# A change to a kernel

A Trainium2 kernel in raw Bass. Each change is traced through the code before it is run; then its result is given, and at the end why.

## The inputs

From the reference program:

~~~python
kernel_name = 'mk_decoder_postln_d2_seqx_r8_2ffb65'
~~~

The reference program's inputs, by name, type and shape:

~~~text
x: float32 [2, 256, 512]
ctx_4096: float32 [2, 512, 512]
mask_1x1xSxS2_ff0: float32 [1, 1, 256, 512]
L0_attn_wq: float32 [4096, 512]
L0_attn_wk: float32 [1024, 512]
L0_attn_wv: float32 [1024, 512]
L0_attn_wo: float32 [512, 4096]
L0_xattn_x1_scale: float32 [1]
L0_xattn_x1_zp: float32 [1]
L0_xattn_x2_scale: float32 [1]
L0_xattn_x2_zp: float32 [1]
L0_ffn_W_res: float32 [16, 512]
L0_ffn_W_pre: float32 [4, 512]
L0_ffn_W_post: float32 [4, 512]
L0_ffn_H_res_base: float32 [4, 4]
L0_ffn_H_pre_base: float32 [4]
L0_ffn_H_post_base: float32 [4]
L0_ffn_gate: float32 [1]
L0_ffn_W_branch: float32 [128, 128]
L1_attn_Wq: float32 [4096, 512]
L1_attn_Wk: float32 [1024, 512]
L1_attn_Wv: float32 [1024, 512]
L1_attn_Wo: float32 [512, 4096]
L1_attn_Wg: float32 [4096, 512]
L1_attn_Win: float32 [32, 512]
L1_attn_dt_bias: float32 [32]
L1_attn_A_log_bias: float32 [32]
L1_attn_gnorm_w: float32 [128]
L1_xattn_Wq: float32 [4096, 512]
L1_xattn_Wk: float32 [1024, 512]
L1_xattn_Wv: float32 [1024, 512]
L1_xattn_Wo: float32 [512, 4096]
L1_xattn_q_norm_w: float32 [128]
L1_xattn_k_norm_w: float32 [128]
L1_ffn_weight: float32 [512, 512]
L1_ffn_bias: float32 [512]
L1_ffn_lora_A: float32 [3, 16, 512]
L1_ffn_lora_B: float32 [3, 512, 16]
L1_ffn_lora_start_indices: int32 [4]
~~~

## The kernel

This version passes the check below. Parts that the changes do not touch are left out, as marked.

~~~python
from contextlib import ExitStack
import math
import concourse.bass as bass
from concourse import mybir
F32 = mybir.dt.float32
F32R = mybir.dt.float32r
BF16 = mybir.dt.bfloat16
I32 = mybir.dt.int32
ALU = mybir.AluOpType
ACT = mybir.ActivationFunctionType
AX = mybir.AxisListType
P = 128
B, L, D = 2, 256, 512
T = B * L
NT = T // P
KC = D // P
C = 512
CT = C // P
HD = 128
NG, GH = 8, 4
STEPS = GH * B
# ... lines 22 to 25 left out
SINK_BLOCK = 10
TAU = 0.1
STREAMS = 4
LORA, RANK = 3, 16
ROUND = 12582912.0
def decoder_kernel(nc, a, out):
    sems = {}
    with ExitStack() as ctx:
        address = {}
        def sb(name, shape, dt=F32):
            address[name] = -(-nc.sbuf_base // 32) * 32
            return ctx.enter_context(nc.sbuf_tensor(name, shape, dt))
        def over(name, shape, host, skip=0):
            return nc.alloc_sbuf_tensor_at(name, shape, F32R, offset=address[host] + skip)
        def sem(name):
            if name not in sems:
                sems[name] = ctx.enter_context(nc.semaphore(name))
            return sems[name]
        def due(value):
            return not isinstance(value, int) or value > 0
        x = sb("x", [P, NT, D])
        xT = sb("xT", [P, KC, T])
        wq = [sb(f"wq{i}", [P, KC, GH * HD]) for i in range(2)]
        wkv = [sb(f"wkv{i}", [P, KC, 2 * HD]) for i in range(2)]
        wo = [sb(f"wo{i}", [P, GH, D]) for i in range(2)]
        wg = [sb(f"wg{i}", [P, KC, GH * HD]) for i in range(2)]
        qT = [sb(f"qT{i}", [P, GH, T]) for i in range(2)]
        kT = [sb(f"kT{i}", [P, B * C]) for i in range(2)]
        v = [sb(f"v{i}", [P, B * CT, HD]) for i in range(2)]
        attT = [sb(f"attT{i}", [P, GH, T]) for i in range(2)]
        tmp = [sb(f"tmp{i}", [P, T]) for i in range(8)]
# ... lines 57 to 59 left out
        ident = sb("ident", [P, P])
# ... lines 61 to 66 left out
        rsum = [sb(f"rsum{i}", [P, 8]) for i in range(2)]
# ... lines 68 to 70 left out
        half = sb("half", [P, NT])
        bank = [ctx.enter_context(nc.psum_tensor(f"bank{i}", [P, 512], F32)) for i in range(8)]
        q2 = sb("q2", [P, B * CT, D])
        quant = sb("quant", [P, 6])
        wmix = sb("wmix", [P, KC, 24])
# ... lines 76 to 94 left out
        dvec = sb("dvec", [P, 4])
        yss = [sb(f"yss{i}", [P, 3, GH]) for i in range(2)]
        amask = sb("amask", [P, 2, C])
        kss = sb("kss", [P, 3, B * CT])
        qss = [sb(f"qss{i}", [P, 2, GH, NT]) for i in range(2)]
        loraA = sb("loraA", [P, KC, LORA * RANK])
        loraB = sb("loraB", [LORA * RANK + 1, D])
        low = sb("low", [64, T])
        starts = sb("starts", [LORA * RANK, 4], I32)
        lim = sb("lim", [LORA * RANK, 2])
# ... lines 105 to 110 stand in the diff
            with engine.Fori(1, count // 2) as i:
                for p in range(2):
                    body(2 * i + p, p)
        def piped_groups(engine, body):
            for g in range(2):
                body(g, g, False)
            with engine.Fori(1, NG // 2 - 1) as i:
                for p in range(2):
                    body(2 * i + p, p, False)
            for g in range(NG - 2, NG):
                body(g, g % 2, g == NG - 1)
        def rope_psum_copies(eng, l, g, j, src):
# ... lines 123 to 127 left out
            eng.activation(tmp[2 + j % 2][64:128, :], src[0:64, :], ACT.Copy).then_inc(sem(f"{l}_unproj"), 1)
# ... lines 129 to 134 left out
        def rope_sum(eng, l, g, j, dst):
# ... lines 136 to 140 left out
            eng.tensor_tensor(dst, tmp[j % 2][:, :], tmp[4 + j % 2][:, :],
                              ALU.add).then_inc(sem(f"{l}_rope"), 1)
# ... lines 143 to 146 left out
        def product(eng, dst, lhs, rhs, start, stop):
            (a_high, a_low), (b_high, b_low) = lhs, rhs
            eng.matmul(dst, a_high, b_high, start=start, stop=False)
            eng.matmul(dst, a_low, b_high, start=False, stop=False)
            return eng.matmul(dst, a_high, b_low, start=False, stop=stop)
        def split(pool, high, low, t, ready):
# ... lines 153 to 155 left out
            last.then_inc(sem("split"), 1)
            pool.wait_ge(sem("split"), ready - 1)
            for c in range(t.shape[1]):
                last = pool.tensor_tensor(low[:, c, :], t[:, c, :], high[:, c, :].bitcast(F32), ALU.subtract)
            last.then_inc(sem("split"), 1)
        def project_split(eng, dst, w, cols, rhs, done):
            for c in range(KC):
                last = product(eng, dst, (w[0][:, c, cols], w[1][:, c, cols]), (rhs[0][c][:, :], rhs[1][c][:, :]),
                               c == 0, c == KC - 1)
            last.then_inc(sem(done), 1)
        def out_split(eng, l, dst, t, heads, w):
            cols = slice(t * P, (t + 1) * P)
            for h in heads:
                last = product(eng, dst[:, :], (att_high[:, h, cols], att_low[:, h, cols]),
                               (w[0][:, h, :], w[1][:, h, :]), h == 0, h == GH - 1)
            if heads[-1] == GH - 1:
                last.then_inc(sem(f"{l}_out"), 1)
        def residual_add(eng, l, g, t, src):
            eng.wait_ge(sem(f"{l}_out"), 4 * g + t + 1)
            if due(4 * (g - 1) + t + 1):
                eng.wait_ge(sem(f"{l}_added"), 4 * (g - 1) + t + 1)
            eng.tensor_tensor(x[:, t, :], x[:, t, :], src[:, :], ALU.add).then_inc(sem(f"{l}_added"), 1)
        OUT_BANKS = [3, 4, 1, 0]
# ... lines 179 to 185 left out
        att_low = over("att_low", [P, GH, T], "attT1")
        wq_high = [over(f"wq_high{i}", [P, KC, GH * HD], f"wg{i}") for i in range(2)]
        wq_low = [over(f"wq_low{i}", [P, KC, GH * HD], f"wq{i}") for i in range(2)]
        wo_low = [over(f"wo_low{i}", [P, GH, D], f"wo{i}") for i in range(2)]
# ... lines 190 to 204 left out
                pe.wait_ge(sem("split"), l0_wk_ready(n))
# ... lines 206 to 221 left out
                    pe.wait_ge(sem("split"), 6 * n)
# ... lines 223 to 257 left out
                        pe.wait_ge(sem("att_low"), 8 * g + s - 1)
# ... lines 259 to 293 left out
                pe.wait_ge(sem("split"), l0_wo_ready(g, last))
                pe.wait_ge(sem("l0_scaled"), 8 * g + 8)
                pe.wait_ge(sem("att_low"), 8 * g + 6)
# ... lines 297 to 299 left out
                pe.wait_ge(sem("att_low"), 8 * g + 8)
# ... lines 301 to 312 left out
        def l0_scalar(act):
# ... lines 314 to 319 left out
            def body(g, p, last):
# ... lines 321 to 329 left out
                def turned(s):
                    act.wait_ge(sem("l0_turn"), 8 * g + s + 1)
                    if due(8 * g + s - 1):
                        act.wait_ge(sem("l0_value"), 8 * g + s - 1)
                    act.activation(probT[s % 2][:, :, :].rearrange("p a b -> p (a b)")[:, 0:3 * P],
                                   bank[5 + s % 2][:, 0:3 * P], ACT.Copy).then_inc(sem("l0_turned"), 1)
                def headed(s):
                    h, b = s // B, s % B
                    act.wait_ge(sem("l0_value"), 8 * g + s + 1)
                    act.activation(att_high[:, h, b * L:(b + 1) * L], bank[7 if s % 2 == 0 else 2][:, 0:L],
                                   ACT.Copy).then_inc(sem("l0_headed"), 1)
# ... lines 341 to 374 left out
            for c in range(KC):
                act.activation(wq_high[0][:, c, :], wq[0][:, c, :], ACT.Copy).then_inc(sem("high_part"), 1)
# ... lines 377 to 381 left out
        def l0_gpsimd(pool):
# ... lines 383 to 388 left out
            def body(g, p, last):
# ... lines 390 to 416 left out
        def l0_vector(dve):
            def body(g, p, last):
                def maxima(s):
# ... lines 420 to 425 left out
                    for n, (at, to) in enumerate(((0, P), (P, 3 * P))):
                        done = dve.tensor_reduce(rmax[s % 2][:, n:n + 1], logit[s % 2][:, 0, at:to], AX.X,
                                                 ALU.max, negate=True)
# ... lines 429 to 436 stand in the diff
                    done.then_inc(sem("l0_norm"), 1)
                def rest(s):
                    h, b = s // B, s % B
                    dve.wait_ge(sem("l0_headed"), 8 * g + s + 1)
                    at = (slice(None), h, slice(b * L, (b + 1) * L))
                    dve.tensor_tensor(att_low[at], bank[7 if s % 2 == 0 else 2][:, 0:L],
                                      att_high[at].bitcast(F32), ALU.subtract).then_inc(sem("att_low"), 1)
                def pair(step, h):
                    step(B * h)
                    step(B * h + 1)
# ... lines 447 to 504 left out
        def sums_and_stats(dve, n, add, done, before):
            for t in range(NT + 1):
                if t < NT:
                    add(t)
                if t:
                    dve.wait_ge(sem(done), before + t)
                    dve.bn_stats(stat[:, t - 1, :], x[:, t - 1, :]).then_inc(sem("ln_stat"), 1)
# ... lines 512 to 523 left out
            pool.wait_ge(sem("half"), 1)
# ... lines 525 to 539 left out
        def ln_scalar(act, n, high=None):
# ... lines 541 to 546 left out
        def fake_quant(eng, t, k, done, seen=0):
# ... lines 548 to 562 left out
            def add(t):
                dve.wait_ge(sem("cross"), t + 1)
                dve.tensor_tensor(x[:, t, :], x[:, t, :], bank[OUT_BANKS[t]][:, :], ALU.add)\
                   .then_inc(sem("cross_added"), 1)
# ... lines 567 to 599 left out
        def step(dve, ins):
            tally[0] += 1
            ins.then_inc(sem("vector_step"), 1)
            dve.wait_ge(sem("vector_step"), tally[0])
# ... lines 604 to 874 left out
                sp.wait_ge(sem("l1_gate"), 4 * g)
# ... lines 876 to 910 left out
                    last.then_inc(sem("l1_gate"), 1)
                def scores(b):
                    for n, (kt, qt) in enumerate(((0, 0), (0, 1), (1, 1))):
                        if due(6 * g + 3 * (b - 1) + n + 1):
                            pe.wait_ge(sem("l1_w"), 6 * g + 3 * (b - 1) + n + 1)
                        pe.matmul(bank[3 + n][:, :], kT[p][:, b * L + kt * P:b * L + (kt + 1) * P],
                                  qT[p][:, :, b * L + qt * P:b * L + (qt + 1) * P], start=True, stop=True)\
                          .then_inc(sem("l1_score"), 1)
# ... lines 919 to 935 left out
                    pe.wait_ge(sem("att_low"), L1_ATT + 4 * g + n)
# ... lines 937 to 941 left out
                    pe.wait_ge(sem("att_low"), L1_ATT + 4 * g + t + 1)
                    out_split(pe, "l1", bank[L1_OUT[t]], t, [0, 1, 2, 3], (l1_wo_high, wo_low[0]))
                pe.wait_ge(sem("split"), L0_SPLIT + 4 * g + 2)
# ... lines 945 to 948 left out
                pe.wait_ge(sem("att_low"), L1_ATT + 4 * g)
# ... lines 950 to 954 left out
                pe.wait_ge(sem("split"), L0_SPLIT + 4 * g + 3)
# ... lines 956 to 961 left out
                pe.wait_ge(sem("split"), L0_SPLIT + 4 * g + 4)
# ... lines 963 to 1008 left out
                def squares(n):
                    act.wait_ge(sem("l1_y"), 4 * g + n + 1)
                    if due(4 * g + n - 1):
                        act.wait_ge(sem("l1_yrms"), 4 * g + n - 1)
                    for h in range(GH):
                        last = act.activation(ysq[:, n % 2, h * P:(h + 1) * P], bank[6 + n % 2][:, h * P:(h + 1) * P],
                                              ACT.Square, accum_out=yss[n % 2][:, 0, h:h + 1])
                    last.then_inc(sem("l1_ysq"), 1)
                def headed(n):
                    act.wait_ge(sem("l1_zturn"), 4 * g + n + 1)
                    if due(4 * g):
                        act.wait_ge(sem("l1_out"), 4 * g)
                    act.activation(att_high[:, :, n * P:(n + 1) * P],
                                   bank[2][:, :].rearrange("p (h t) -> p h t", h=GH), ACT.Copy,
                                   scale=dvec[:, 0:1]).then_inc(sem("l1_headed"), 1)
# ... lines 1024 to 1105 left out
                    dve.wait_ge(sem("l1_gate"), 4 * g + t + 1)
# ... lines 1107 to 1138 left out
                       .then_inc(sem("att_low"), 1)
# ... lines 1140 to 1201 left out
        def kv_tensor(pe):
            def body(g, p):
# ... lines 1204 to 1231 left out
        X_SPLIT = L0_SPLIT + 4 * NG - 1
        X_LOW = (STEPS + NT) * NG
        wo_high = over("wo_high", [P, GH, D], "q2", KC * T * 4)
        def raw_keys(p, half_):
            return tmp[4 * p + half_]
        def x_load_keys(sp, g, p):
            if due(2 * (g - 1)):
                sp.wait_ge(sem("x_kturn"), 2 * (g - 1))
            for half_ in range(2):
                sp.dma_start(raw_keys(p, half_)[:, :],
                             a["kv_keys"][bass.ds(g, 1)][:, :, half_ * 512:(half_ + 1) * 512].rearrange("a p n -> (a p) n"))\
                  .then_inc(sem(f"x_keys{p}"), 16)
            if due(4 * (g - 1)):
                sp.wait_ge(sem("x_proj"), 4 * (g - 1))
            sp.dma_start(wq[p][:, :, :], weights_of("x_wq", g))\
              .then_inc(sem(f"x_wq{p}"), 16)
        def x_load_values(sp, g, p):
            if due(8 * (g - 1)):
                sp.wait_ge(sem("x_value"), 8 * (g - 1))
            sp.dma_start(flat(v[p]), a["kv_values"][bass.ds(g, 1)].rearrange("a p n -> (a p) n")).then_inc(sem(f"x_values{p}"), 16)
        def x_load_outputs(sp, g, p):
# ... lines 1253 to 1313 stand in the diff
                                                    prob[s % 2][:, c, (2 * half_ + kt) * P:(2 * half_ + kt + 1) * P],
# ... lines 1315 to 1404 stand in the diff
                        act.wait_ge(sem("x_turn"), 16 * g + 2 * (s - 1))
                    for c in range(2):
                        last = act.activation(prob[s % 2][:, c, :], logit[s % 2][:, c, :], ACT.Exp,
                                              bias=rmax[s % 2][:, c:c + 1], accum_out=rsum[s % 2][:, c:c + 1])
                    last.then_inc(sem("x_exp"), 1)
                def turned(s):
                    if due(8 * g + s - 1):
                        act.wait_ge(sem("x_value"), 8 * g + s - 1)
                    for half_ in range(2):
                        act.wait_ge(sem("x_turn"), 16 * g + 2 * s + half_ + 1)
# ... lines 1415 to 1513 stand in the diff
                    for c in range(2):
                        dve.wait_ge(sem("x_score"), 16 * g + 2 * s + c + 1)
                        dve.scalar_tensor_tensor(logit[s % 2][:, c, :], bank[3 + c][:, :],
                                                 qss[p][:, 1, h, 2 * b + c:2 * b + c + 1], amask[:, c, :],
                                                 ALU.mult, ALU.add).then_inc(sem("x_scaled"), 1)
                    dve.wait_ge(sem("x_scaled"), 16 * g + 2 * s + 2)
                    dve.tensor_reduce(rmax[s % 2][:, 0:2], logit[s % 2][:, :, :], AX.X, ALU.max, negate=True)\
# ... lines 1521 to 1575 stand in the diff
            for c in range(KC):
                pe.wait_ge(sem("ln_xT"), NT * 5)
                last = pe.matmul(bank[7][0:NR, :], loraA[:, c, :], xT[:, c, :], start=(c == 0), stop=(c == KC - 1))
            last.then_inc(sem("lora"), 1)
            for t in range(NT):
                dst = bank[OUT_BANKS[t]]
                for c in range(KC):
                    pe.matmul(dst[:, :], xT[:, c, t * P:(t + 1) * P], wq[0][:, c, :], start=(c == 0), stop=False)
                pe.wait_ge(sem("low"), 2)
                pe.matmul(dst[:, :], low[0:NR + 1, t * P:(t + 1) * P], loraB[:, :], start=False, stop=True)\
# ... lines 1586 to 1594 left out
        def ffn_vector(dve):
            dve.wait_ge(sem("lora"), 1)
            dve.wait_ge(sem("low_ones"), 1)
            for b in range(B):
                dve.tensor_scalar(low[0:NR, b * L:(b + 1) * L], bank[7][0:NR, b * L:(b + 1) * L],
                                  sel[:, b:b + 1], None, ALU.mult).then_inc(sem("low"), 1)
            def add(t):
                dve.wait_ge(sem("ffn"), t + 1)
                dve.tensor_tensor(x[:, t, :], x[:, t, :], bank[OUT_BANKS[t]][:, :], ALU.add)\
                   .then_inc(sem("ffn_added"), 1)
# ... lines 1605 to 1607 left out
        def _(sp):
# ... lines 1609 to 1616 left out
            for dst, name in ((quant[:, 0:4], "quant"), (base[:, :], "base"), (gate[:, 0:1], "gate")):
                sp.dma_start(dst, a[name].broadcast_to([P, dst.shape[1]])).then_inc(sem("ld_small"), 16)
# ... lines 1619 to 1647 left out
            l1_load_ahead(sp, 1, 1)
            with nc.sync.Fori(1, NG // 2) as i:
                for p in range(2):
# ... lines 1651 to 1656 stand in the diff
            for g in range(2):
                x_load_values(sp, g, g)
# ... lines 1659 to 1665 stand in the diff
                    x_load_values(sp, 2 * i + p, p)
                    x_load_outputs(sp, 2 * i + p, p)
            sp.wait_ge(sem("x_proj"), 4 * (NG - 1))
            sp.dma_start(wq[0][:, :, :], a["ffn_w"]).then_inc(sem("ld_ffn"), 16)
            for dst, name in ((loraA[:, :, :], "loraA"), (loraB[:, :], "loraB"), (lim[:, :], "lim")):
                sp.dma_start(dst, a[name]).then_inc(sem("ld_ffn"), 16)
            sp.dma_start(starts[:, :], a["starts"].broadcast_to([LORA * RANK, 4])).then_inc(sem("ld_ffn"), 16)
# ... lines 1673 to 1677 left out
        def _(act):
# ... lines 1679 to 1682 left out
            sink_scalar(act)
            l1_high_first(act)
# ... lines 1685 to 1690 stand in the diff
        @block.gpsimd
        def _(pool):
            pool.memset(half[:, :], -0.5).then_inc(sem("half"), 1)
# ... lines 1694 to 1703 left out
            pool.memset(low[:, :], 1.0).then_inc(sem("low_ones"), 1)
# ... lines 1705 to 1725 left out
        def _(dve):
# ... lines 1727 to 1730 left out
            mix_vector(dve)
            ln_vector(dve, 2)
# ... lines 1733 to 1738 stand in the diff
            ffn_select(dve)
            ln_vector(dve, 4)
            ffn_vector(dve)
            ln_vector(dve, 5)
def kernel(**inputs):
# ... lines 1744 to 1762 left out
    first = np.where(rows[:P, None] >= 107, key[None, :P], f32(1.0))
# ... lines 1764 to 1818 left out
~~~

## The check

Each version is built for the chip and then run in the instruction-level simulator with its race detector on. The run must end, and the outputs must be finite and agree with the reference within bounds. A version can fail by a data race, a semaphore race, a deadlock, NaN or inf, wrong values, a read of memory that it has not written, or a refusal by the build. The simulator fills memory that was never written with NaN and refuses most reads of bytes that still belong to an earlier tile. The race detector takes semaphore waits and drains, with what follows from them, as order. Queue order serves between TensorE's matmuls and transposes, except in the row-tile case below; on another engine it does not order a compute instruction's write after an earlier compute instruction's read, whatever the distance. It also counts as data races, when nothing orders them, two engines on one PSUM bank and 32-partition quadrant, reads included; two matmuls from different row tiles of one tiling mode into one bank and quadrant; and two Pool instructions in which different Q7 cores both read or both write the same 16 partitions, the cores being counted from each operand's start partition. A wait on an engine's compute instruction covers its earlier compute instructions. Most reads of SBUF or PSUM bytes last written under another tensor's name are refused, padding included.

## Change 1, to the kernel above

~~~diff
--- before.py
+++ after.py
@@ -105,6 +105,7 @@
         sel = sb("sel", [LORA * RANK, 16])
         sig = [sb(f"sig{i}", [P, GH * HD]) for i in range(2)]
         ysq = sb("ysq", [P, 2, GH * HD], BF16)
+        klow0 = sb("klow0", [P, B * C])
         def groups(engine, body, count=NG):
             for g in range(2):
                 body(g, g)
@@ -429,8 +430,8 @@
                     done.then_inc(sem("l0_max"), 1)
                 def normalise(s):
                     dve.wait_ge(sem("l0_exp"), 8 * g + s + 1)
-                    dve.reciprocal(rsum[s % 2][:, 2:4], rsum[s % 2][:, 0:2]).then_inc(sem("l0_recip"), 1)
-                    dve.wait_ge(sem("l0_recip"), 8 * g + s + 1)
+                    dve.reciprocal(rsum[s % 2][:, 2:4], rsum[s % 2][:, 0:2]).then_inc(sem("recip"), 1)
+                    dve.wait_ge(sem("recip"), 8 * g + s + 1)
                     for n, (at, to) in enumerate(((0, P), (P, 3 * P))):
                         done = dve.tensor_scalar(prob[s % 2][:, 0, at:to], prob[s % 2][:, 0, at:to],
                                                  rsum[s % 2][:, 2 + n:3 + n], None, ALU.mult)
@@ -1253,61 +1254,76 @@
             if due(4 * (g - 1)):
                 sp.wait_ge(sem("x_out"), 4 * (g - 1))
             sp.dma_start(wo[p][:, :, :], weights_of("x_wo", g)).then_inc(sem(f"x_wo{p}"), 16)
-        def x_wo_ready(g, last_group=False):
-            return X_SPLIT + 4 * g + (4 if last_group else 6)
-        def x_wq_ready(n):
-            return X_SPLIT + (2 if isinstance(n, int) and n == 0 else 4 * n)
+        VALUE_BANKS = [2, 7]
+        q_high = [over(f"q_high{i}", [P, GH, T], f"qT{i}") for i in range(2)]
+        q_low = [[over(f"q_low{i}{h}", [P, T], host, at) for h, (host, at) in enumerate(homes)]
+                 for i, homes in enumerate(((("wkv0", 0), ("wkv0", T * 4), ("wkv1", 0), ("wkv1", T * 4)),
+                                            (("tmp6", 0), ("tmp7", 0), ("sig0", 0), ("sig1", 0))))]
+        k_high = [over(f"k_high{i}", [P, B * C], f"kT{i}") for i in range(2)]
+        k_low = [over("k_low0", [P, B * C], "klow0"), over("k_low1", [P, B * C], "wmix")]
+        def high_chunk(act, done, high, t, c):
+            act.activation(high[:, c, :], t[:, c, :], ACT.Copy).then_inc(sem(done), 1)
+        def low_chunk(pool, done, high, low, t, c):
+            pool.tensor_tensor(low[:, c, :], t[:, c, :], high[:, c, :].bitcast(F32), ALU.subtract)\
+                .then_inc(sem(done), 1)
+        def x_wo_chunk(g, c, last_group):
+            return KC * (2 * g + (0 if last_group else 1)) + c + 1
+        def x_wq_chunk(m, c):
+            return c + 1 if isinstance(m, int) and m == 1 else KC * (2 * m - 2) + c + 1
+        def x_step(p, s):
+            return (p, s // GH, s % GH) if s >= 0 else (1 - p, 1, STEPS + s - GH)
         def x_tensor(pe):
-            def query(n, p, h):
+            def query(m, p, h, freed):
                 if h == 0:
-                    pe.wait_ge(sem("split"), x_wq_ready(n))
-                if h < 2:
-                    if due(4 * (n - 1) + 3 + h):
-                        pe.wait_ge(sem("x_qmean"), 4 * (n - 1) + 3 + h)
-                    if due(4 * (n - 2) + 3 + h):
-                        pe.wait_ge(sem("x_added"), 4 * (n - 2) + 3 + h)
-                else:
-                    if due(4 * n + h - 1):
-                        pe.wait_ge(sem("x_qmean"), 4 * n + h - 1)
-                project_split(pe, bank[(h + 1) % 2][:, :], (wq_high[p], wq_low[p]),
+                    if isinstance(m, int) and m == 0:
+                        pe.wait_ge(sem("split"), X_SPLIT + 2)
+                    else:
+                        pe.wait_ge(sem("x_split"), x_wq_chunk(m, KC - 1))
+                if freed:
+                    pe.wait_ge(sem(freed[0]), freed[1])
+                project_split(pe, bank[h % 2][:, :], (wq_high[p], wq_low[p]),
                               slice(h * HD, (h + 1) * HD), x_xT, "x_proj")
-            def query_sums(n, p, h):
-                pe.wait_ge(sem("x_q"), 4 * n + h + 1)
+            def query_sums(m, h):
+                pe.wait_ge(sem("x_q"), 2 * (4 * m + h) + 2)
+                if due(4 * m + h - 1):
+                    pe.wait_ge(sem("x_qmean"), 4 * m + h - 1)
                 for t in range(NT):
-                    last = pe.matmul(bank[(h + 1) % 2][:, t:t + 1], tmp[2 + h % 2][:, t * P:(t + 1) * P],
+                    last = pe.matmul(bank[VALUE_BANKS[h % 2]][:, L + t:L + t + 1], tmp[2 + h % 2][:, t * P:(t + 1) * P],
                                      ones[:, 0:1], start=True, stop=True)
                 last.then_inc(sem("x_qss"), 1)
-            def turn_keys(n, p):
-                for half_ in range(2):
-                    pe.wait_ge(sem("x_kn"), 2 * n + half_ + 1)
-                    pe.wait_ge(sem("x_turned"), 16 * n)
-                    for t in range(4):
-                        last = pe.transpose(bank[5 + half_][:, t * P:(t + 1) * P],
-                                            raw_keys(p, half_)[:, t * P:(t + 1) * P], ident[:, :])
-                    last.then_inc(sem("x_kturn"), 1)
+            def turn_keys(m, p, half_, turned):
+                pe.wait_ge(sem("x_kn"), 2 * m + half_ + 1)
+                if turned is not None:
+                    pe.wait_ge(sem("x_turned"), turned)
+                for t in range(4):
+                    last = pe.transpose(bank[5 + half_][:, t * P:(t + 1) * P],
+                                        raw_keys(p, half_)[:, t * P:(t + 1) * P], ident[:, :])
+                last.then_inc(sem("x_kturn"), 1)
             def body(g, p, last_group):
-                n, turn = g + 1, 8 * (g - p) + 16
-                def ahead(step, *h):
-                    if not last_group:
-                        step(n, 1 - p, *h)
+                n = g + 1
+                first = isinstance(g, int) and g == 0
                 def scores(s):
-                    h, b = s // B, s % B
-                    if s == 0:
-                        if due(4 * (g - 1) + 2):
-                            pe.wait_ge(sem("x_added"), 4 * (g - 1) + 2)
-                        pe.wait_ge(sem("x_q"), 4 * g + 4)
-                        pe.wait_ge(sem("x_k"), 2 * g + 2)
+                    b, h = s // GH, s % GH
+                    if b == 0:
+                        pe.wait_ge(sem("x_qlow"), 4 * g + h + 1)
+                    if h == 0:
+                        pe.wait_ge(sem("x_klow"), 2 * g + b + 1)
+                    keys_ = slice(b * C, (b + 1) * C)
                     for c in range(2):
-                        if due(16 * g + 2 * (s - 1) + c + 1):
-                            pe.wait_ge(sem("x_scaled"), 16 * g + 2 * (s - 1) + c + 1)
-                        pe.matmul(bank[3 + c][:, :], qT[p][:, h, b * L + c * P:b * L + (c + 1) * P],
-                                  kT[p][:, b * C:(b + 1) * C], start=True, stop=True)\
-                          .then_inc(sem("x_score"), 1)
+                        if due(16 * g + 2 * s + c - 1):
+                            pe.wait_ge(sem("x_scaled"), 16 * g + 2 * s + c - 1)
+                        rows_ = slice(b * L + c * P, b * L + (c + 1) * P)
+                        product(pe, bank[3 + c][:, :], (q_high[p][:, h, rows_], q_low[p][h][:, rows_]),
+                                (k_high[p][:, keys_], k_low[p][:, keys_]), True, True).then_inc(sem("x_score"), 1)
                 def turn_probs(s):
                     pe.wait_ge(sem("x_norm"), 8 * g + s + 1)
                     for half_ in range(2):
-                        if due(16 * g + 2 * (s - 1) + half_ + 1):
-                            pe.wait_ge(sem("x_turned"), 16 * g + 2 * (s - 1) + half_ + 1)
+                        if due(16 * g + 2 * s + half_ - 1):
+                            pe.wait_ge(sem("x_turned"), 16 * g + 2 * s + half_ - 1)
+                        if s == 6 and half_ == 0 and not last_group:
+                            pe.wait_ge(sem("x_klow"), 2 * n + 1)
+                        if s == -1 and half_ == 1:
+                            pe.wait_ge(sem("x_klow"), 2 * g + 2)
                         for kt in range(2):
                             for c in range(2):
                                 last = pe.transpose(bank[5 + half_][:, kt * L + c * P:kt * L + (c + 1) * P],
@@ -1315,90 +1331,96 @@
                                                     ident[:, :])
                         last.then_inc(sem("x_turn"), 1)
                 def values(s):
-                    b = s % B
+                    at, b, h = x_step(p, s)
+                    if s == 0:
+                        pe.wait_ge(sem(f"x_values{p}"), 8 * (g - p) + 16)
                     if due(X_LOW + 8 * g + s - 1):
                         pe.wait_ge(sem("att_low"), X_LOW + 8 * g + s - 1)
                     for kt in range(CT):
                         if kt % 2 == 0:
                             pe.wait_ge(sem("x_turned"), 16 * g + 2 * s + kt // 2 + 1)
-                        last = pe.matmul(bank[VALUE_BANKS[s % 2]][:, 0:L], v[p][:, b * CT + kt, :],
+                        last = pe.matmul(bank[VALUE_BANKS[s % 2]][:, 0:L], v[at][:, b * CT + kt, :],
                                          probT[s % 2][:, kt, :], start=(kt == 0), stop=(kt == CT - 1))
                     last.then_inc(sem("x_value"), 1)
-                scores(0)
-                ahead(query, 0)
-                scores(1)
-                ahead(query_sums, 0)
-                ahead(query, 1)
-                scores(2)
-                turn_probs(0)
-                ahead(query_sums, 1)
-                pe.wait_ge(sem(f"x_values{p}"), turn)
-                for s in range(3, STEPS):
+                def out_early(t):
+                    pe.wait_ge(sem("x_split"), x_wo_chunk(g, KC - 1, last_group))
+                    pe.wait_ge(sem("att_low"), X_LOW + 8 * g + 4)
+                    if last_group:
+                        pe.wait_ge(sem("x_added"), 4 * g + t - 1)
+                    else:
+                        pe.wait_ge(sem("x_qlow"), 4 * n + t + 1)
+                    out_split(pe, "x", bank[t % 2], t, [0, 1, 2, 3], (wo_high, wo_low[p]))
+                def out_late(t):
+                    pe.wait_ge(sem("att_low"), X_LOW + 8 * g)
+                    pe.wait_ge(sem("x_qlow"), 4 * g + t + 1)
+                    out_split(pe, "x", bank[t % 2], t, [0, 1, 2, 3], (wo_high, wo_low[1 - p]))
+                for s in range(STEPS):
                     scores(s)
-                    turn_probs(s - 2)
-                    values(s - 3)
-                ahead(query, 2)
-                turn_probs(6)
-                values(5)
-                ahead(query_sums, 2)
-                ahead(query, 3)
-                turn_probs(7)
-                values(6)
-                ahead(query_sums, 3)
-                ahead(turn_keys)
-                w = (wo_high, wo_low[p])
-                pe.wait_ge(sem("split"), x_wo_ready(g, last_group))
-                pe.wait_ge(sem("x_scaled"), 16 * g + 16)
-                pe.wait_ge(sem("att_low"), X_LOW + 8 * g + 6)
-                out_split(pe, "x", bank[3], 0, [0, 1, 2], w)
-                values(7)
-                out_split(pe, "x", bank[4], 1, [0, 1, 2], w)
-                pe.wait_ge(sem("att_low"), X_LOW + 8 * g + 8)
-                out_split(pe, "x", bank[3], 0, [3], w)
-                out_split(pe, "x", bank[4], 1, [3], w)
+                    if s or not first:
+                        turn_probs(s - 1)
+                    if s in (1, 2):
+                        query_sums(g, s + 1)
+                    if s in (5, 6) and not last_group:
+                        query_sums(n, s - 5)
+                    if s < 2:
+                        query(g, p, s + 2, ("x_qlow", s + 1) if first else ("x_added", 4 * g - 3 + s))
+                    elif s < 4:
+                        if not first:
+                            out_late(s)
+                    elif s < 6:
+                        if not last_group:
+                            query(n, 1 - p, s - 4, ("x_qlow", s - 1) if first else ("x_added", 4 * g - 5 + s))
+                    else:
+                        out_early(s - 6)
+                        if not last_group:
+                            turn_keys(n, 1 - p, s - 6, 16 * g + 2 * (s - 1) + s - 5)
+                    if s or not first:
+                        values(s - 1)
                 if last_group:
-                    if due(4 * g):
-                        pe.wait_ge(sem("x_added"), 4 * g)
-                for t in (2, 3):
-                    if not last_group:
-                        pe.wait_ge(sem("x_qmean"), 4 * n + t + 1)
-                    out_split(pe, "x", bank[OUT_BANKS[t]], t, [0, 1, 2, 3], w)
-            for h in (0, 2):
-                query(0, 0, h)
-                query(0, 0, h + 1)
-                query_sums(0, 0, h)
-                query_sums(0, 0, h + 1)
-            turn_keys(0, 0)
+                    w = (wo_high, wo_low[p])
+                    turn_probs(7)
+                    pe.wait_ge(sem("x_scaled"), 16 * g + 16)
+                    pe.wait_ge(sem("att_low"), X_LOW + 8 * g + 7)
+                    out_split(pe, "x", bank[3], 2, [0, 1, 2], w)
+                    values(7)
+                    out_split(pe, "x", bank[4], 3, [0, 1, 2], w)
+                    pe.wait_ge(sem("att_low"), X_LOW + 8 * g + 8)
+                    out_split(pe, "x", bank[3], 2, [3], w)
+                    out_split(pe, "x", bank[4], 3, [3], w)
+            for h in range(2):
+                query(0, 0, h, None)
+            for half_ in range(2):
+                turn_keys(0, 0, half_, None)
+            for h in range(2):
+                query_sums(0, h)
             piped_groups(nc.tensor, body)
-        VALUE_BANKS = [2, 7]
+        def x_squares(act, m, p, half_):
+            if half_ == 0:
+                act.wait_ge(sem(f"x_keys{p}"), 16 * (m - p) + 32)
+            for t in range(half_ * CT, (half_ + 1) * CT):
+                last = act.activation(ysq[:, half_, t % CT * P:(t % CT + 1) * P],
+                                      raw_keys(p, half_)[:, t % CT * P:(t % CT + 1) * P], ACT.Square,
+                                      accum_out=kss[:, 0, t:t + 1])
+            last.then_inc(sem("x_ksq"), 1)
+        def x_scalar_first(act):
+            for half_ in range(2):
+                x_squares(act, 0, 0, half_)
         def x_scalar(act):
-            def squares(n, p):
-                if due(16 * (n - p) + 32):
-                    act.wait_ge(sem(f"x_keys{p}"), 16 * (n - p) + 32)
-                for t in range(B * CT):
-                    last = act.activation(ysq[:, t // CT, t % CT * P:(t % CT + 1) * P],
-                                          raw_keys(p, t // CT)[:, t % CT * P:(t % CT + 1) * P], ACT.Square,
-                                          accum_out=kss[:, 0, t:t + 1])
-                last.then_inc(sem("x_ksq"), 1)
-            def query(n, p, h):
-                act.wait_ge(sem("x_proj"), 4 * n + h + 1)
-                if due(4 * n + h - 1):
-                    act.wait_ge(sem("x_qss"), 4 * n + h - 1)
-                if h == 0:
-                    if due(16 * (n - 1)):
-                        act.wait_ge(sem("x_score"), 16 * (n - 1))
-                act.activation(tmp[2 + h % 2][:, :], bank[(h + 1) % 2][:, :], ACT.Square)
-                act.activation(qT[p][:, h, :], bank[(h + 1) % 2][:, :], ACT.Copy).then_inc(sem("x_q"), 1)
-            def keys_out(n, p):
-                for half_ in range(2):
-                    act.wait_ge(sem("x_kturn"), 2 * n + half_ + 1)
-                    act.activation(kT[p][:, half_ * C:(half_ + 1) * C], bank[5 + half_][:, :], ACT.Copy,
-                                   scale=dvec[:, 3:4]).then_inc(sem("x_k"), 1)
+            def query(m, p, h):
+                act.wait_ge(sem("x_proj"), 4 * m + h + 1)
+                if due(16 * (m - 1)):
+                    act.wait_ge(sem("x_score"), 16 * (m - 1))
+                act.activation(q_high[p][:, h, :], bank[h % 2][:, :], ACT.Copy).then_inc(sem("x_q"), 1)
+                if due(4 * m + h - 1):
+                    act.wait_ge(sem("x_qss"), 4 * m + h - 1)
+                act.activation(tmp[2 + h % 2][:, :], bank[h % 2][:, :], ACT.Square).then_inc(sem("x_q"), 1)
+            def keys_out(m, p, half_):
+                act.wait_ge(sem("x_kturn"), 2 * m + half_ + 1)
+                act.activation(k_high[p][:, half_ * C:(half_ + 1) * C], bank[5 + half_][:, :], ACT.Copy,
+                               scale=dvec[:, 3:4]).then_inc(sem("x_k"), 1)
             def body(g, p, last_group):
                 n = g + 1
-                def ahead(step, *h):
-                    if not last_group:
-                        step(n, 1 - p, *h)
+                first = isinstance(g, int) and g == 0
                 def exps(s):
                     act.wait_ge(sem("x_max"), 8 * g + s + 1)
                     if due(16 * g + 2 * (s - 1)):
@@ -1415,99 +1437,131 @@
                         act.activation(probT[s % 2][:, 2 * half_:2 * half_ + 2, :].rearrange("p a b -> p (a b)"),
                                        bank[5 + half_][:, :], ACT.Copy).then_inc(sem("x_turned"), 1)
                 def headed(s):
-                    h, b = s // B, s % B
-                    if s == 0:
-                        if due(4 * g):
-                            act.wait_ge(sem("x_out"), 4 * g)
+                    at, b, h = x_step(p, s)
+                    if s >= 0 and h == 0:
+                        if due(4 * g - 2 + 2 * b):
+                            act.wait_ge(sem("x_out"), 4 * g - 2 + 2 * b)
                     act.wait_ge(sem("x_value"), 8 * g + s + 1)
                     act.activation(att_high[:, h, b * L:(b + 1) * L], bank[VALUE_BANKS[s % 2]][:, 0:L],
                                    ACT.Copy).then_inc(sem("x_headed"), 1)
-                exps(0)
-                ahead(query, 0)
-                ahead(squares)
-                exps(1)
-                ahead(query, 1)
-                turned(0)
-                exps(2)
-                for s in range(3, STEPS):
-                    turned(s - 2)
+                def out_weights(chunks):
+                    act.wait_ge(sem(f"x_wo{p}"), 8 * (g - p) + 16)
+                    if due(4 * g):
+                        act.wait_ge(sem("x_out"), 4 * g)
+                    for c in chunks:
+                        high_chunk(act, "x_high", wo_high, wo[p], c)
+                def query_weights(m, pm, chunks):
+                    act.wait_ge(sem(f"x_wq{pm}"), 8 * (m - pm) + 16)
+                    if due(4 * (m - 1)):
+                        act.wait_ge(sem("x_proj"), 4 * (m - 1))
+                    for c in chunks:
+                        high_chunk(act, "x_high", wq_high[pm], wq[pm], c)
+                more = not isinstance(g, int) or g < NG - 2
+                for s in range(STEPS):
+                    if s or not first:
+                        turned(s - 1)
                     exps(s)
-                    headed(s - 3)
-                ahead(query, 2)
-                turned(6)
-                headed(5)
-                ahead(query, 3)
-                turned(7)
-                headed(6)
-                ahead(keys_out)
-                headed(7)
+                    if first and s in (1, 2):
+                        if s == 1:
+                            act.wait_ge(sem("l1_gate"), 4 * NG)
+                        query_weights(1, 1, (2 * s - 2, 2 * s - 1))
+                    if s == 4:
+                        out_weights((0, 1, 2))
+                    if s == 5:
+                        out_weights((3,))
+                    if s in (6, 7) and more:
+                        query_weights(g + 2, p, (2 * s - 12, 2 * s - 11))
+                    if s < 2:
+                        query(g, p, s + 2)
+                    if s in (4, 5) and not last_group:
+                        query(n, 1 - p, s - 4)
+                    if s in (2, 3) and not last_group:
+                        x_squares(act, n, 1 - p, s - 2)
+                    if s in (6, 7) and not last_group:
+                        keys_out(n, 1 - p, s - 6)
+                    if s or not first:
+                        headed(s - 1)
+                if last_group:
+                    turned(7)
+                    headed(7)
             query(0, 0, 0)
-            squares(0, 0)
-            for h in range(1, GH):
-                query(0, 0, h)
-            keys_out(0, 0)
+            query(0, 0, 1)
+            for half_ in range(2):
+                keys_out(0, 0, half_)
             piped_groups(nc.scalar, body)
         def x_gpsimd_first(pool):
             pool.wait_ge(sem("high_part"), L1_HIGH + 2 + KC + 3 * (NG - 1) + 2)
             low_weights(pool, "split", wq_high[0], wq_low[0], wq[0])
+            x_key_pow(pool, 0)
+        def x_key_pow(pool, m):
+            pool.wait_ge(sem("x_kmean"), m + 1)
+            mean, rms = (kss[:, k, :].rearrange("p (b t) -> p b t", b=B) for k in (1, 2))
+            pool.tensor_tensor(rms, mean, half[:, :].unsqueeze(1).broadcast_to([P, B, CT]), ALU.pow)\
+                .then_inc(sem("x_krms"), 1)
         def x_gpsimd(pool):
-            def key_pow(n):
-                pool.wait_ge(sem("x_kmean"), n + 1)
-                mean, rms = (kss[:, k, :].rearrange("p (b t) -> p b t", b=B) for k in (1, 2))
-                pool.tensor_tensor(rms, mean, half[:, :].unsqueeze(1).broadcast_to([P, B, CT]), ALU.pow)\
-                    .then_inc(sem("x_krms"), 1)
-            def query_pow(n, p, h):
-                pool.wait_ge(sem("x_qmean"), 4 * n + h + 1)
+            def query_pow(m, p, h):
+                pool.wait_ge(sem("x_qmean"), 4 * m + h + 1)
                 pool.tensor_tensor(qss[p][:, 1, h, :], qss[p][:, 0, h, :], half[:, :], ALU.pow)\
                     .then_inc(sem("x_qrms"), 1)
             def body(g, p, last_group):
+                def out_weights(chunks):
+                    for c in chunks:
+                        pool.wait_ge(sem("x_high"), x_wo_chunk(g, c, last_group))
+                        low_chunk(pool, "x_split", wo_high, wo_low[p], wo[p], c)
+                def query_weights(m, pm, chunks):
+                    for c in chunks:
+                        pool.wait_ge(sem("x_high"), x_wq_chunk(m, c))
+                        low_chunk(pool, "x_split", wq_high[pm], wq_low[pm], wq[pm], c)
+                first = isinstance(g, int) and g == 0
+                query_pow(g, p, 2)
+                if first:
+                    query_weights(1, 1, (0, 1))
+                query_pow(g, p, 3)
+                if first:
+                    query_weights(1, 1, (2, 3))
                 if not last_group:
-                    key_pow(g + 1)
-                pool.wait_ge(sem(f"x_wo{p}"), 8 * (g - p) + 16)
-                if due(4 * g):
-                    pool.wait_ge(sem("x_out"), 4 * g)
-                split(pool, wo_high, wo_low[p], wo[p], x_wo_ready(g, last_group))
+                    x_key_pow(pool, g + 1)
+                out_weights((0, 1, 2))
                 if not last_group:
                     query_pow(g + 1, 1 - p, 0)
+                out_weights((3,))
+                if not last_group:
                     query_pow(g + 1, 1 - p, 1)
                 if not isinstance(g, int) or g < NG - 2:
-                    if due(8 * (g - p) + 32):
-                        pool.wait_ge(sem(f"x_wq{p}"), 8 * (g - p) + 32)
-                    split(pool, wq_high[p], wq_low[p], wq[p], x_wq_ready(g + 2))
-                if not last_group:
-                    query_pow(g + 1, 1 - p, 2)
-                    query_pow(g + 1, 1 - p, 3)
-            key_pow(0)
+                    query_weights(g + 2, p, (0, 1, 2, 3))
             query_pow(0, 0, 0)
             query_pow(0, 0, 1)
-            pool.wait_ge(sem("x_wq1"), 16)
-            pool.wait_ge(sem("l1_gate"), 4 * NG)
-            split(pool, wq_high[1], wq_low[1], wq[1], x_wq_ready(1))
-            query_pow(0, 0, 2)
-            query_pow(0, 0, 3)
             piped_groups(nc.gpsimd, body)
+        def x_key_mean(dve, m):
+            dve.wait_ge(sem("x_ksq"), 2 * m + 2)
+            dve.tensor_scalar(kss[:, 1, :], kss[:, 0, :], 1.0 / HD, 1e-5, ALU.mult, ALU.add)\
+               .then_inc(sem("x_kmean"), 1)
         def x_vector(dve):
-            def key_mean(n, p):
-                dve.wait_ge(sem("x_ksq"), n + 1)
-                dve.tensor_scalar(kss[:, 1, :], kss[:, 0, :], 1.0 / HD, 1e-5, ALU.mult, ALU.add)\
-                   .then_inc(sem("x_kmean"), 1)
-            def norm_keys(n, p):
-                dve.wait_ge(sem("x_krms"), n + 1)
+            def norm_keys(m, p):
+                dve.wait_ge(sem("x_krms"), m + 1)
                 for half_ in range(2):
                     k = raw_keys(p, half_)[:, :].rearrange("p (t c) -> p t c", t=CT)
                     rms = kss[:, 2, half_ * CT:(half_ + 1) * CT].unsqueeze(2).broadcast_to([P, CT, HD])
                     dve.tensor_tensor(k, k, rms, ALU.mult).then_inc(sem("x_kn"), 1)
-            def query_mean(n, p, h):
-                dve.wait_ge(sem("x_qss"), 4 * n + h + 1)
-                dve.tensor_scalar(qss[p][:, 0, h, :], bank[(h + 1) % 2][:, 0:NT], HD * 1e-5, None, ALU.add)\
+            def keys_rest(m, p, half_):
+                dve.wait_ge(sem("x_k"), 2 * m + half_ + 1)
+                at = (slice(None), slice(half_ * C, (half_ + 1) * C))
+                dve.scalar_tensor_tensor(k_low[p][at], bank[5 + half_][:, :], dvec[:, 3:4],
+                                         k_high[p][at].bitcast(F32), ALU.mult, ALU.subtract)\
+                   .then_inc(sem("x_klow"), 1)
+            def query_rest(m, p, h):
+                dve.wait_ge(sem("x_q"), 2 * (4 * m + h) + 1)
+                dve.tensor_tensor(q_low[p][h][:, :], bank[h % 2][:, :], q_high[p][:, h, :].bitcast(F32),
+                                  ALU.subtract).then_inc(sem("x_qlow"), 1)
+            def query_mean(m, p, h):
+                dve.wait_ge(sem("x_qss"), 4 * m + h + 1)
+                dve.tensor_scalar(qss[p][:, 0, h, :], bank[VALUE_BANKS[h % 2]][:, L:L + NT], HD * 1e-5, None, ALU.add)\
                    .then_inc(sem("x_qmean"), 1)
             def body(g, p, last_group):
                 n = g + 1
-                def ahead(step, *h):
-                    if not last_group:
-                        step(n, 1 - p, *h)
+                first = isinstance(g, int) and g == 0
                 def logits(s):
-                    h, b = s // B, s % B
+                    b, h = s // GH, s % GH
                     dve.wait_ge(sem("x_qrms"), 4 * g + h + 1)
                     if due(8 * g + s - 1):
                         dve.wait_ge(sem("x_exp"), 8 * g + s - 1)
@@ -1521,55 +1575,61 @@
                        .then_inc(sem("x_max"), 1)
                 def normalise(s):
                     dve.wait_ge(sem("x_exp"), 8 * g + s + 1)
-                    dve.reciprocal(rsum[s % 2][:, 2:4], rsum[s % 2][:, 0:2]).then_inc(sem("x_recip"), 1)
-                    dve.wait_ge(sem("x_recip"), 8 * g + s + 1)
+                    dve.reciprocal(rsum[s % 2][:, 2:4], rsum[s % 2][:, 0:2]).then_inc(sem("recip"), 1)
+                    dve.wait_ge(sem("recip"), STEPS * NG + 8 * g + s + 1)
                     for c in range(2):
                         last = dve.tensor_scalar(prob[s % 2][:, c, :], prob[s % 2][:, c, :],
                                                  rsum[s % 2][:, 2 + c:3 + c], None, ALU.mult)
                     last.then_inc(sem("x_norm"), 1)
                 def low(s):
-                    h, b = s // B, s % B
+                    at, b, h = x_step(p, s)
                     dve.wait_ge(sem("x_headed"), 8 * g + s + 1)
                     at = (slice(None), h, slice(b * L, (b + 1) * L))
                     dve.tensor_tensor(att_low[at], bank[VALUE_BANKS[s % 2]][:, 0:L], att_high[at].bitcast(F32),
                                       ALU.subtract).then_inc(sem("att_low"), 1)
-                logits(0)
-                logits(1)
-                normalise(0)
-                ahead(key_mean)
-                ahead(query_mean, 0)
-                logits(2)
-                normalise(1)
-                ahead(norm_keys)
-                ahead(query_mean, 1)
-                for s in range(3, STEPS):
+                def add(m, t):
+                    residual_add(dve, "x", m, t, bank[t % 2])
+                for s in range(STEPS):
                     logits(s)
-                    normalise(s - 1)
-                    if s >= 4:
-                        low(s - 4)
-                normalise(7)
-                low(4)
-                ahead(query_mean, 2)
-                low(5)
-                ahead(query_mean, 3)
-                low(6)
-                low(7)
+                    if s >= 2 or not first:
+                        low(s - 2)
+                    if s == 0 and not first:
+                        add(g - 1, 1)
+                    if s in (1, 2):
+                        query_rest(g, p, s + 1)
+                        query_mean(g, p, s + 1)
+                    if s in (3, 4) and not first:
+                        add(g - 1, s - 1)
+                    if s == 4 and not last_group:
+                        x_key_mean(dve, n)
+                    if s in (5, 6) and not last_group:
+                        query_rest(n, 1 - p, s - 5)
+                        query_mean(n, 1 - p, s - 5)
+                    if s == 7 and not last_group:
+                        add(g, 0)
+                    normalise(s)
+                    if s == 5 and not last_group:
+                        norm_keys(n, 1 - p)
+                    if s in (6, 7) and not last_group:
+                        keys_rest(n, 1 - p, s - 6)
                 if last_group:
-                    sums_and_stats(dve, 4, lambda t: residual_add(dve, "x", g, t, bank[OUT_BANKS[t]]),
-                                   "x_added", 4 * g)
-                else:
-                    for t in range(NT):
-                        residual_add(dve, "x", g, t, bank[OUT_BANKS[t]])
+                    low(6)
+                    low(7)
+                    homes = [bank[0], bank[1], bank[3], bank[4]]
+                    sums_and_stats(dve, 4, lambda t: residual_add(dve, "x", g, t, homes[t]), "x_added", 4 * g)
+            norm_keys(0, 0)
+            for h in range(2):
+                query_rest(0, 0, h)
+            for half_ in range(2):
+                keys_rest(0, 0, half_)
+            for h in range(2):
+                query_mean(0, 0, h)
+            dve.wait_ge(sem("ld_mask"), 16)
+            piped_groups(nc.vector, body)
+        def x_vector_first(dve):
             dve.wait_ge(sem("ld_l1"), 16 * 4)
             dve.tensor_tensor(dvec[:, 3:4], dvec[:, 1:2], dvec[:, 2:3], ALU.mult)
-            key_mean(0, 0)
-            query_mean(0, 0, 0)
-            query_mean(0, 0, 1)
-            norm_keys(0, 0)
-            query_mean(0, 0, 2)
-            query_mean(0, 0, 3)
-            dve.wait_ge(sem("ld_mask"), 16)
-            piped_groups(nc.vector, body)
+            x_key_mean(dve, 0)
         NR = LORA * RANK
         def ffn_tensor(pe):
             pe.wait_ge(sem("ld_ffn"), 16 * 5)
@@ -1651,6 +1711,7 @@
                     l1_load_ahead(sp, 2 * i + p, p)
             sp.wait_ge(sem("l1_rope"), 5 * NG)
             sp.wait_ge(sem("l1_gate"), 4 * NG)
+            sp.dma_start(amask[:, :, :], a["amask"]).then_inc(sem("ld_mask"), 16)
             for g in range(2):
                 x_load_keys(sp, g, g)
             sp.wait_ge(sem("l1_y"), 4 * NG)
@@ -1659,7 +1720,6 @@
             sp.wait_ge(sem("l1_out"), 4 * NG)
             for g in range(2):
                 x_load_outputs(sp, g, g)
-            sp.dma_start(amask[:, :, :], a["amask"]).then_inc(sem("ld_mask"), 16)
             with nc.sync.Fori(1, NG // 2) as i:
                 for p in range(2):
                     x_load_keys(sp, 2 * i + p, p)
@@ -1685,6 +1745,7 @@
             ln_scalar(act, 2)
             dt_scalar(act)
             l1_scalar(act)
+            x_scalar_first(act)
             ln_scalar(act, 3, xT_high)
             x_scalar(act)
             ln_scalar(act, 4)
@@ -1733,6 +1794,7 @@
             dve.wait_ge(sem("ld_l1"), 16 * 4)
             dt_vector(dve)
             l1_vector(dve)
+            x_vector_first(dve)
             ln_vector(dve, 3)
             ln_split(dve, 3)
             x_vector(dve)
~~~

### Trace

1. The hunks, in the diff's order.
- Allocation: `klow0`, [P, 1024] fp32, 4096 bytes per partition.
- Layer 0 `normalise`: `l0_recip` becomes `recip`, same counts.
- Aliases `q_high` (on `qT`), `q_low` (on `wkv0/1`, `tmp6/7`, `sig0/1`), `k_high` (on `kT`), `k_low` (on `klow0`, `wmix`). `x_tensor`: projections in `bank[h % 2]`, query sums in columns `L + t` of banks 2/7, scores as split products; semaphores `x_split`, `x_qlow`, `x_klow`.
- `values`, `out_early`, `out_late`, new step loop and prologue; `x_squares`, `x_scalar_first`; ScalarE `query` now Copy then Square, each incrementing `x_q`.
- `headed`, weight high parts on ScalarE (`x_high`), low parts on Pool; `x_key_pow`, `x_key_mean`, `keys_rest`, `query_rest`, `query_mean`.
- Cross `normalise` on `recip` with an offset; new VectorE loop; `x_vector_first`.
- Two sync hunks: the `amask` load moves ahead of `x_load_keys`.
- Calls to `x_scalar_first` and `x_vector_first` before layer norm 3.

2. Space and semaphores. The printed SBUF tensors come to roughly 167 KiB, and several allocations are left out, so the total cannot be formed. Two semaphores go and five come, a net gain of three; the full count is in lines left out. No printed line shows a refusal.

3. Does the shared `recip` count correctly? Layer 0 waits `8 * g + s + 1`, ending at 64 for g=7, s=7. The cross layer waits `STEPS * NG + 8 * g + s + 1`: 65 first, 128 last. Only VectorE increments it, and each wait follows its own increment, so no other increment can meet it.

4. Operands and first writers of the new names.
- `q_high[p][:, h, :]` is written by the ScalarE Copy and read by `query_rest` after `x_q >= 2(4m+h)+1`.
- `q_low` is written by `query_rest` and read by `scores` after `x_qlow >= 4g+h+1`.
- `k_high` and `k_low` follow the same chain through `x_k` and `x_klow`.
- Each VectorE op has one PSUM tensor input, and the Pool ops touch SBUF only. float32r outputs from ScalarE and VectorE go to SBUF.
- `q_low[0]` puts two 2048-byte pieces in each 4096-byte `wkv`, which fits.
- `k_low1` is 4096 bytes on `wmix`, which has 4·24·4 = 384; the tensors it runs over stand in lines left out.

5. Can the early key work hang or race? `x_scalar_first` waits `x_keys0 >= 32`, two loads of 16, and brings `x_ksq` to 2. `x_key_mean(dve, 0)` waits for 2, `x_key_pow(pool, 0)` for `x_kmean >= 1`, `norm_keys` for `x_krms >= 1`. The chain runs one way in the printed lines; where `x_gpsimd_first` is called is left out. `dvec[:, 3:4]` is written without an increment. Its ScalarE reader waits `x_kturn`, which follows `x_kn`, a later VectorE instruction, and `keys_rest` waits `x_k` behind that. Both reads are covered.

6. Are the two engines kept apart on `bank[h % 2]`? Prologue, m=0, h=0. TensorE projects into bank 0 and sets `x_proj` = 1. ScalarE then runs:
`act.activation(q_high[p][:, h, :], bank[h % 2][:, :], ACT.Copy).then_inc(sem("x_q"), 1)`, giving `x_q` = 1;
the `x_qss` wait is skipped, as `due(-1)` is false;
`act.activation(tmp[2 + h % 2][:, :], bank[h % 2][:, :], ACT.Square).then_inc(sem("x_q"), 1)`, giving `x_q` = 2.
VectorE `query_rest(0, 0, 0)` waits `2 * (4 * m + h) + 1` = 1 and reads `bank[h % 2][:, :]`, all of bank 0 on all four quadrants.
Its earlier wait in `x_vector` is `x_krms >= 1`, which traces to `x_squares(0)`, issued before the query. Nothing places the read after the Square. In the other direction, the Square's only waits precede it and concern `x_proj`, so nothing places it after the VectorE read. The Trainium skill, "PSUM — Partial Sum Buffer", states that a ScalarE read and a VectorE read of one bank and quadrant collide, and the check counts this pair as a data race. The old code had one ScalarE increment after both reads and no VectorE read of the projection. This is an unordered pair on every schedule.

7. Does it recur? For h=1, VectorE waits 3 while the Square on bank 1 gives 4. For m=3, h=2 it waits 29 against 30. Before it, `logits(1)` waits `x_qrms`, `x_exp >= 8g` and `x_score`, and `low(-1)` waits `headed(-1)`. That `headed` comes after `query(g, p, 2)` in ScalarE step 0, so this instance is ordered for g ≥ 1. The prologue instances h=0 and h=1 have no such cover.

8. Are banks 2 and 7 safe as homes for the query sums? Take g=0, TensorE step s=1.
- `query_sums(0, 2)` writes bank 2, columns 256..259, giving `x_qss` = 3.
- `query(0, 0, 3)` waits `x_qlow >= 2`.
- `values(0)` writes `bank[2][:, 0:L]` after `x_values0 >= 16` and `x_turned >= 1`, then `x_turned >= 2`; the `x_turned` waits trace to `normalise(0)`.

VectorE `query_mean(0, 0, 2)` reads bank 2 in its step 1, after `x_qss >= 3`. `values(0)` has no wait on `x_qmean`, and `query_mean` has none on `x_value`. The columns differ, but the bank and quadrants are the same, so a second unordered pair follows, later than step 6.

9. Are banks 0/1 free when TensorE rewrites them? `query(0, 0, 2)` waits `x_qlow >= 1`. The Square's read is covered by `scores(0)` waiting `x_klow >= 1`, behind `keys_out`, which follows both squares on ScalarE. For g=1, s=0 the wait is `x_added >= 1`, the add of `out_early(0)`; s=4 waits `x_added >= 3`, the add of `out_late(2)`. These match the banks.

10. Do banks 5/6 and the weight counts agree? `turn_keys` waits `x_turned >= 16g+11` (bank 5 of `turned(5)`) at s=6 and `16g+14` (bank 6 of `turned(6)`) at s=7. `turn_probs(6)` waits `x_klow >= 2n+1` and `turn_probs(-1)` waits `2g+2`, the reads by `keys_rest`. Chunk order: wq(1) 1..4, wo(0) 5..8, wq(2) 9..12. At g=5, wo is 45..48 and wq(7) 49..52; wo(6) is 53..56 and wo(7) is 4·14+1 = 57..60. The formulas reproduce the issue order, so no wait is left unmet.

11. The moved `amask` load follows `l1_rope` and `l1_gate`, and its reader keeps `dve.wait_ge(sem("ld_mask"), 16)`. The `l1_gate` wait dropped from Pool reappears on ScalarE before `query_weights(1, 1, ...)`, so that guard survives.

12. Weighing. The first fault met is the unordered ScalarE Square and VectorE subtract on bank 0 in the cross-attention prologue, certain on every schedule. The bank 2 pair of step 8 comes next. The overrun of `k_low1` past `wmix` is first written late in group 0 and rests on unseen lines, as does a build refusal for space or semaphores. The forecast is a data race on a PSUM bank.

Verdict before the run: it fails with a data race (chance of passing: 3 in 100).

### Result

The version failed with a data race.

~~~text
PsumBankConflict: PSUM bank conflict (core 0): DVE READ(bank0) and the earlier Activation READ(bank0) both use PSUM bank 0, partitions 0-31, and nothing orders them: the earlier instruction is Activation instruction #1043 and engine DVE is only synchronized with Activation instructions through #1042.
Prior Instruction I-2180 : ACT Activation out=[dt.float32@tmp2_set:[[512, 128], [1, 512]]] in=[dt.float32@bank0_set:[[512, 128], [1, 512]], 0, 1, 0] func=ActivationFunctionType.Square  update:S[x_q]++1
Current Instruction I-13180 : DVE TensorTensor wait:S[x_q]>=1 out=[dt.float32r@q_low00_83_set:[[512, 128], [1, 512]]] in=[dt.float32@bank0_set:[[512, 128], [1, 512]], dt.float32@q_high0_81_set:[[2048, 128], [1, 512]]] op=AluOpType.subtract  update:S[x_qlow]++1
~~~

## Trying a fix

Step 6 found it: Activation #1043, the Square, and the VectorE subtract share bank 0, with DVE synchronized through #1042, the Copy. `query_rest` must count both `x_q` increments. Step 8's `query_mean`/`values` pair on banks 2 and 7 needs `x_qmean` waits for all four later heads.

~~~diff
--- before.py
+++ after.py
@@ -1335,4 +1335,8 @@
                     if s == 0:
                         pe.wait_ge(sem(f"x_values{p}"), 8 * (g - p) + 16)
+                    if s in (0, 1):
+                        pe.wait_ge(sem("x_qmean"), 4 * g + s + 3)
+                    if s in (4, 5) and not last_group:
+                        pe.wait_ge(sem("x_qmean"), 4 * n + s - 3)
                     if due(X_LOW + 8 * g + s - 1):
                         pe.wait_ge(sem("att_low"), X_LOW + 8 * g + s - 1)
@@ -1551,5 +1555,5 @@
                    .then_inc(sem("x_klow"), 1)
             def query_rest(m, p, h):
-                dve.wait_ge(sem("x_q"), 2 * (4 * m + h) + 1)
+                dve.wait_ge(sem("x_q"), 2 * (4 * m + h) + 2)
                 dve.tensor_tensor(q_low[p][h][:, :], bank[h % 2][:, :], q_high[p][:, h, :].bitcast(F32),
                                   ALU.subtract).then_inc(sem("x_qlow"), 1)
~~~

`x_qlow` now follows both ScalarE reads, and `values(0)`, `values(1)`, `values(4)` and `values(5)` follow the `query_mean` on their bank. Each awaited mean depends on query sums issued earlier on TensorE and on `headed` of an earlier step, so no cycle arises. The remaining risk is `k_low1` running past `wmix` over tensors in left-out lines, or another race hidden by the first. A pass is likelier than not. Chance of passing: 77 in 100.

The patched version passed the check.

The pass confirms that the `x_q` wait and the added `x_qmean` waits leave no hang; it was not run on a chip. It is a cure: the overlap of Square and subtract that it takes away is the fault itself. Neither hunk was tested alone, so the step 8 pair was never reported by a run. In the forecast, "Each awaited mean depends on" a `headed` of an earlier step is false for g=0, s=0: `low(-1)` is skipped there.

## Why change 1 failed

Two engines must be kept apart per PSUM bank and quadrant, reads included. The rule is in the check and in the Trainium skill, "PSUM — Partial Sum Buffer". Before the change VectorE did not read the projection, and the query sums shared no bank with `values`.

By that page a chip is harmed too: overlapping ScalarE and VectorE reads raise `PSUM_COLLISION` and mostly return wrong data (not run for this kernel).

The trace in hindsight. The forecast was right. Step 6 decided it. Step 7 leaves out m=0, h=2 (5 against 6): `low(-1)` is skipped when `first`, so in the printed lines that instance has no cover either. Step 2 says "roughly 167 KiB"; the printed tensors with `klow0` add up to 176,400 bytes before padding, about 172 KiB. The space and semaphore doubts of step 2 rested on left-out lines; the version built and ran, which settles them. Step 4's overrun of `k_low1` past `wmix` and step 5's call site of `x_gpsimd_first` also rested on left-out lines; the patched version touches neither and passed, so the check clears them. Step 8's pair holds in the code but was not reached; it names bank 2 at `values(0)`, and by the same lines `values(1)`, `values(4)` and `values(5)` met it as well.

To carry over. When a change adds an access to a PSUM bank on a second engine, list every access of the other engines to that bank in the same quadrants and check that waits place each of them before or after the new one. A wait met by the instruction that produces the SBUF operand does not cover a later access; two reads collide as well.
